# A change to a kernel

A Trainium2 kernel in raw Bass. Each change is traced through the code before it is run; then its result is given, and at the end why.

## The inputs

The reference program's inputs, by name, type and shape:

~~~text
x: float32 [50000, 128]
src: int32 [12500]
dst: int32 [12500]
edge_attr_128: float32 [12500, 128]
edge_attr_20: float32 [12500, 20]
edge_weight: float32 [12500]
L0_gnn_bn_weight: float32 [128]
L0_gnn_bn_bias: float32 [128]
L0_gnn_bn_mean: float32 [128]
L0_gnn_bn_var: float32 [128]
L0_gnn_t: float32 []
L0_gnn_W1: float32 [128, 256]
L0_gnn_b1: float32 [256]
L0_gnn_ln_weight: float32 [256]
L0_gnn_ln_bias: float32 [256]
L0_gnn_W2: float32 [256, 128]
L0_gnn_b2: float32 [128]
L1_gnn_w1: float32 [128, 128]
L1_gnn_b1: float32 [128]
L1_gnn_w2: float32 [128, 128]
L1_gnn_b2: float32 [128]
L1_gnn_gamma: float32 [128]
L1_gnn_beta: float32 [128]
L2_gnn_W_in2f: float32 [128, 128]
L2_gnn_W_f1: float32 [20, 128]
L2_gnn_b_f1: float32 [128]
L2_gnn_W_f2: float32 [128, 128]
L2_gnn_b_f2: float32 [128]
L2_gnn_W_o1: float32 [128, 128]
L2_gnn_b_o1: float32 [128]
L2_gnn_W_o2: float32 [128, 128]
L2_gnn_b_o2: float32 [128]
L3_gnn_W1l: float32 [128, 128]
L3_gnn_b1l: float32 [128]
L3_gnn_W1r: float32 [128, 128]
L3_gnn_W2l: float32 [128, 128]
L3_gnn_b2l: float32 [128]
L3_gnn_W2r: float32 [128, 128]
~~~

## The kernel

This version passes the check below. Parts that the changes do not touch are left out, as marked.

~~~python
import concourse.bass as bass
import numpy as np
from concourse import mybir
from contextlib import ExitStack
F32, BF16, I32 = mybir.dt.float32, mybir.dt.bfloat16, mybir.dt.int32
ALU, ACT, AX = mybir.AluOpType, mybir.ActivationFunctionType, mybir.AxisListType
N, E, D, RBF = 50000, 12500, 128, 20
P, R = 125, 4
G = P * R
NG, EG = N // G, E // G
SPLIT = 112
U = 4
EPS = 1e-5
NOWHERE = 100000
# ... lines 15 to 25 left out
class At:
    def __init__(self, k, c):
        self.k, self.c = k, c
        self.slot = c % U
# ... lines 30 to 37 left out
def wait(eng, sem, at, per=1, late=0, base=0):
# ... lines 39 to 58 left out
def rows(table, at, base=0):
    ap = table[bass.ds(at.n * G + base, G), :] if not at.fixed() else table[at.n * G + base:at.n * G + base + G, :]
# ... lines 61 to 67 left out
    def sem(self, name):
        self.taken.append(self.nc.alloc_semaphore(name=name))
        return self.taken[-1]
# ... lines 71 to 76 left out
def sem_list(K, name, n=U):
    return [K.sem(f"{name}{i}") for i in range(n)]
def setup(nc, K, I):
    def keep(name, shape, dt=F32):
        return K.ctx.enter_context(nc.sbuf_tensor(name, shape, dt))
    def sem(name):
        return K.sem(name)
    K.ident = keep("ident", [128, 128])
    K.eps, K.one, K.tiny = keep("eps", [128, 1]), keep("one", [128, 1]), keep("tiny", [128, 1])
    K.bn_sum, K.fold, K.bs, K.bo = keep("bn_sum", [128, 2]), keep("fold", [128, 8]), keep("bs", [128, 1]), keep("bo", [128, 1])
    K.last = keep("last", [P, EG, R])
    K.spc, K.alone = keep("spc", [128, 128]), keep("alone", [128, 128])
    K.ones3 = keep("ones3", [128, 128], BF16)
    K.ones_all = K.ones3
    K.col = {n: i for i, n in enumerate(COLS)}
    K.cols = keep("cols", [128, len(COLS)])
    K.mats = keep("mats", [128, 1920])
    K.W1c, K.W2 = K.mats[:, 0:256], K.mats[:, 256:512].rearrange("p (h n) -> p h n", h=2)
    K.wi = {n: i for i, n in enumerate(WEIGHTS)}
    K.bo2_rows = K.mats[:, 1792:1920]
    K.wf1 = keep("wf1", [RBF, 128])
    K.bias, K.bias_y = keep("bias", [128, 384], BF16), keep("bias_y", [128, 512], BF16)
    K.bias_s, K.bias_u = keep("bias_s", [128, 512], BF16), keep("bias_u", [128, 512], BF16)
    K.twice, K.cm = keep("twice", [128, 128]), keep("cm", [128, 128])
    K.same = keep("same", [128, E + 1], BF16)
    K.half, K.ob = keep("half", [128, 1]), keep("ob", [128, 1])
# ... lines 103 to 109 stand in the diff
        def tmp(name, shape, dt=F32):
            return ctx.enter_context(nc.sbuf_tensor(name, shape, dt))
        rows_ = tmp("brows", [128, 384])
        part = [tmp(f"bpart{i}", [128, 384], BF16) for i in range(3)]
        rest = [tmp(f"brest{i}", [128, 384]) for i in range(2)]
        mean, mean2 = tmp("mean_w", [128, 2]), tmp("mean_w2", [128, 4])
        fl, fl2 = tmp("fl", [P, EG, R]), tmp("fl2", [P, EG, R])
        doubled, centred = sem("doubled"), sem("centred")
        cols_in, mats_in, rows_in, idx_in, f1_in = sem("cols_in"), sem("mats_in"), sem("rows_in"), sem("idx_in"), sem("f1_in")
        consts, made, sq, split, wide, slots = sem("consts"), sem("made"), sem("sq"), sem("split"), sem("wide"), sem("slots")
        with nc.Block() as block:
# ... lines 121 to 147 left out
            def _(pool):
# ... lines 149 to 153 left out
                nc.gpsimd.iota(K.slot[:, :, :], pattern=[[G, EG], [1, R]], base=N, channel_multiplier=R).then_inc(slots, 1)
# ... lines 155 to 157 left out
            def _(dve):
                chain = [0]
                def link(ins):
                    chain[0] += 1
                    ins.then_inc(made, 1)
                    dve.wait_ge(made, chain[0])
# ... lines 164 to 166 left out
                for a, b in ((0, 256), (256, 384)):
                    link(nc.vector.reduce_sum(mean[:, 0:1], rows_[:, a:b], AX.X))
# ... lines 169 to 186 left out
                link(nc.vector.reduce_sum(mean[:, 0:1], K.W1c, AX.X))
                link(nc.vector.tensor_scalar(mean[:, 1:2], mean[:, 0:1], 1.0 / 256, None, ALU.mult))
                link(nc.vector.tensor_scalar(K.W1c, K.W1c, mean[:, 1:2], None, ALU.subtract))
                link(nc.vector.reduce_sum(mean2[:, 0:2], K.W2, AX.X))
                link(nc.vector.tensor_scalar(mean2[:, 2:4], mean2[:, 0:2], 1.0 / 128, None, ALU.mult))
                for h in range(2):
                    link(nc.vector.tensor_scalar(K.W2[:, h, :], K.W2[:, h, :], mean2[:, 2 + h:3 + h], None, ALU.subtract))
                dve.wait_ge(sq, 2)
                link(nc.vector.tensor_tensor(K.c("s0"), K.c("tmp"), K.c("bn_weight"), ALU.mult))
                link(nc.vector.tensor_tensor(K.c("o0"), K.c("s0"), K.c("bn_mean"), ALU.mult))
                link(nc.vector.tensor_tensor(K.c("o0"), K.c("bn_bias"), K.c("o0"), ALU.subtract))
                dve.wait_ge(centred, 1)
# ... lines 199 to 204 stand in the diff
                link(nc.vector.tensor_scalar(fl2[:, :, :], fl[:, :, :], float(NOWHERE), None, ALU.mult))
                link(nc.vector.tensor_tensor(K.to_d[:, :, :], K.dst, fl2[:, :, :], ALU.add))
def scatter_rows(nc, pool, table, idx, data, sem, limit):
    for g in range(EG):
        for r in range(R):
            pool.indirect_dma_start(out=table, out_offset=bass.IndirectOffsetOnAxis(ap=idx[:, g, r:r + 1], axis=0),
                                    in_=data(g, r), in_offset=None, bounds_check=limit,
                                    oob_is_err=False).then_inc(sem, 16)
def gather_rows(nc, pool, data, table, idx, sem, before=lambda g: None):
    for g in range(EG):
        before(g)
        for r in range(R):
            pool.indirect_dma_start(out=data(g, r), out_offset=None, in_=table,
                                    in_offset=bass.IndirectOffsetOnAxis(ap=idx[:, g, r:r + 1], axis=0)).then_inc(sem(g), 16)
# ... lines 219 to 224 left out
def past(eng, sem, t, per=1):
    if t >= 0:
        eng.wait_ge(sem, (t + 1) * per)
# ... lines 228 to 242 left out
class Deferred:
    def __init__(self, nc, K, ctx):
        self.nc, self.K, self.count = nc, K, 0
        self.made, self.rows_in = K.sem("df_made"), K.sem("df_rows")
        self.rows, self.rest = [ctx.enter_context(nc.sbuf_tensor(f"df_{n}", [128, 2 * D], F32)) for n in ("rows", "rest")]
        self.part = [ctx.enter_context(nc.sbuf_tensor(f"df_part{i}", [128, 2 * D], BF16)) for i in range(3)]
        self.mean = ctx.enter_context(nc.sbuf_tensor("df_mean", [128, 2], F32))
    def load(self, sp):
        sp.dma_start(self.rows[:, :], self.K.I["brows"][:, 384:640]).then_inc(self.rows_in, 16)
    def link(self, dve, ins):
        self.count += 1
        ins.then_inc(self.made, 1)
        dve.wait_ge(self.made, self.count)
    def centre(self, dve, block):
        nc, mean = self.nc, self.mean
        self.link(dve, nc.vector.reduce_sum(mean[:, 0:1], block, AX.X))
        self.link(dve, nc.vector.tensor_scalar(mean[:, 1:2], mean[:, 0:1], 1.0 / 128, None, ALU.mult))
        self.link(dve, nc.vector.tensor_scalar(block, block, mean[:, 1:2], None, ALU.subtract))
    def on_vector(self, dve, n):
        nc, K, rows, rest, part = self.nc, self.K, self.rows, self.rest, self.part
# ... lines 263 to 268 left out
        elif n == 2:
            dve.wait_ge(self.rows_in, 16)
            self.centre(dve, rows[:, 0:D])
            self.centre(dve, rows[:, D:2 * D])
            self.link(dve, nc.vector.tensor_scalar(K.cm[:, :], K.ident[:, :], 1.0, -1.0 / 128, ALU.mult, ALU.add))
        elif n == 3:
            self.link(dve, nc.vector.tensor_copy(part[0][:, :], rows[:, :]))
            self.link(dve, nc.vector.tensor_tensor(rest[:, :], rows[:, :], part[0][:, :], ALU.subtract))
            self.link(dve, nc.vector.tensor_copy(part[1][:, :], rest[:, :]))
            self.link(dve, nc.vector.tensor_tensor(rows[:, :], rest[:, :], part[1][:, :], ALU.subtract))
            self.link(dve, nc.vector.tensor_copy(part[2][:, :], rows[:, :]))
# ... lines 280 to 286 left out
def gen_all(nc, K, out):
    ctx = ExitStack()
    def sb(n, shape, dt=F32, k=2):
        return [ctx.enter_context(nc.sbuf_tensor(f"g_{n}{i}", shape, dt)) for i in range(k)]
    def sem(n):
        return K.sem(f"g_{n}")
# ... lines 293 to 297 left out
    NX = 8
# ... lines 299 to 304 left out
    with ctx:
        X = sb("x", [128, G], k=NX)
# ... lines 307 to 311 left out
        node = sb("node", [P, N // P], I32, k=1)[0]
        pen = sb("pen", [128, E], BF16, k=1)[0]
        dT = sb("dT", [128, CH + 1], I32)
        XS, XD, AT = sb("xs", [P, R, D], k=3), sb("xd", [P, R, D], k=3), sb("at", [128, G], k=3)
# ... lines 316 to 326 left out
        df = Deferred(nc, K, ctx)
        shifted = sem("shifted")
        noded, map_init, map_set, map_got = [sem(n) for n in ("noded", "map_init", "map_set", "map_got")]
        with nc.Block() as block:
            @block.gpsimd
            def _(pool):
                nc.gpsimd.iota(node[:, :], pattern=[[1, N // P]], base=0, channel_multiplier=N // P).then_inc(noded, 1)
                for g in range(EG):
                    past(pool, xsT, g - 3)
                    for r in range(R):
                        pool.indirect_dma_start(out=XS[g % 3][:, r, :], out_offset=None, in_=K.I["x"],
                                                in_offset=bass.IndirectOffsetOnAxis(ap=K.src[:, g, r:r + 1], axis=0)).then_inc(xs_in[g % 3], 16)
                    past(pool, xdT, g - 3)
                    for r in range(R):
                        pool.indirect_dma_start(out=XD[g % 3][:, r, :], out_offset=None, in_=K.I["x"],
                                                in_offset=bass.IndirectOffsetOnAxis(ap=K.dst[:, g, r:r + 1], axis=0)).then_inc(xd_in[g % 3], 16)
# ... lines 343 to 346 left out
                    for h in range(2 * g, min(2 * g + 2, EG)):
                        for r in range(R):
                            pool.indirect_dma_start(out=K.M, out_offset=bass.IndirectOffsetOnAxis(ap=K.to_d[:, h, r:r + 1], axis=0),
                                                    in_=K.slot[:, h, r:r + 1], in_offset=None, bounds_check=N - 1,
                                                    oob_is_err=False).then_inc(map_set, 16)
                    for h in range(max(0, 2 * g - 26), EG if g == EG - 1 else max(0, 2 * g - 24)):
                        for r in range(R):
                            pool.indirect_dma_start(out=K.from_[:, h, r:r + 1], out_offset=None, in_=K.M,
                                                    in_offset=bass.IndirectOffsetOnAxis(ap=K.src[:, h, r:r + 1], axis=0)).then_inc(map_got, 16)
                pool.wait_ge(map_got, 16 * EG * R)
            @block.sync
            def _(sp):
                def load(q, t):
                    past(sp, o, q - NX)
                    sp.dma_start(X[q % NX][:, :], K.I["xT"][128 * t:128 * t + 128, :]).then_inc(x_in[q % NX], 16)
# ... lines 362 to 364 left out
                def store(q):
                    kind, t = seq[q]
                    base = G * t + (N if kind == "edge" else 0)
# ... lines 368 to 370 left out
                def clear(q):
                    kind, t = seq[q]
                    move(sp, slots_of(K.acc, t, N if kind == "edge" else 0), zero[:, :], cleared)
# ... lines 374 to 383 left out
                df.load(sp)
# ... lines 385 to 389 left out
                move(sp, slots_of(K.acc, EG, N), zero[:, :], cleared)
# ... lines 391 to 395 left out
            def _(pe):
                def first(q, b):
# ... lines 398 to 415 left out
                def second(q):
                    past(pe, x1, q - 2)
                    for j in range(R):
                        nc.tensor.matmul(pO[q % 2][0:P, D * j:D * j + D], X[q % NX][:, P * j:P * j + P], K.twice[:, :], start=j == 0, stop=False)
# ... lines 420 to 431 left out
                def turn_xd(q, g):
                    past_slot(pe, xd_in, g, 64)
                    bank_free(("xd", g))
                    for j in range(R):
                        m = nc.tensor.transpose(pE[:, P * j:P * j + P], XD[g % 3][:, j, :], K.ident[0:P, 0:P])
                    m.then_inc(xdT, 1)
                uses = []
                walk(seq, [(-1, "edge", lambda q, g: uses.append(("xd", g))), (-8, "edge", lambda q, g: uses.append(("xs", g)))])
# ... lines 440 to 444 left out
                walk(seq, [(1, "all", lambda q: first(q, 0)), (-1, "edge", turn_xd), (1, "all", lambda q: first(q, 1)), (2, "all", turn_z),
                           (3, "all", second), (-8, "edge", turn_xs)])
            @block.scalar
            def _(act):
                def hidden(q):
# ... lines 450 to 455 left out
                    nc.scalar.activation(HT[q % 2][:, :], X[q % NX][:, :], ACT.Relu, bias=K.ob[:, :], scale=K.c("s0")).then_inc(hid, 1)
# ... lines 457 to 492 left out
                def own(q, g):
                    past(act, xdT, g)
                    past(act, o, q - NX)
                    nc.scalar.activation(X[q % NX][:, :], pE[:, 0:G], ACT.Identity, bias=K.half[:, :]).then_inc(xdc, 1)
# ... lines 497 to 515 left out
            def _(dve):
                def reduce(q):
                    past(dve, sq, 2 * q + 1)
                    past(dve, ls, q - 2)
                    nc.vector.reduce_sum(SS[q % 2][:, :], SQ[q % 2][:, :, :], AX.X).then_inc(red, 1)
# ... lines 521 to 526 left out
                def reduce_o(q):
                    past(dve, sqo, q)
                    past(dve, lo, q - 2)
                    nc.vector.reduce_sum(SO[q % 2][:, :], SQO[q % 2][:, :, :], AX.X).then_inc(so, 1)
# ... lines 531 to 535 left out
                def shift(q, t):
                    dve.wait_ge(x_in[q % NX], landed[q])
                    nc.vector.tensor_scalar(X[q % NX][:, :], X[q % NX][:, :], K.half[:, :], None, ALU.add).then_inc(shifted, 1)
# ... lines 539 to 605 left out
                walk(seq, [(0, "all", lambda q: df.on_vector(dve, q)), (-5, "edge", maximum), (1, "all", reduce), (-4, "edge", fall), (4, "all", reduce_o), (-1, "edge", share),
# ... lines 607 to 609 left out
class Prepared:
    def __init__(self, nc, K, bank, ctx):
        self.nc, self.K, self.bank = nc, K, bank
        self.made, self.told = K.sem("pr_made"), K.sem("pr_told")
        self.count = 0
    def link(self, dve, ins):
        self.count += 1
        ins.then_inc(self.made, 1)
        dve.wait_ge(self.made, self.count)
    def on_tensor(self, pe, n):
        nc, K, bank = self.nc, self.K, self.bank
# ... lines 621 to 627 left out
        nc, K, bank = self.nc, self.K, self.bank
# ... lines 629 to 637 left out
def gin(nc, K):
# ... lines 639 to 647 left out
    ctx = ExitStack()
    with ctx:
        def sb(n, shape, dt=F32, k=2):
            return [ctx.enter_context(nc.sbuf_tensor(f"gin_{n}{i}", shape, dt)) for i in range(k)]
        def sem(n):
            return K.sem(f"gin_{n}")
        X, HR = sb("x", [P, 2 * R, D], k=4), sb("hr", [P, 2 * R, D], k=3)
        XE, HE, XS = sb("xe", [P, R, D]), sb("he", [P, R, D]), sb("xs", [P, R, D], k=4)
        XT, UT, SUM = sb("xT", [128, G]), sb("uT", [128, G]), sb("sum", [128, G])
        SU = sb("su", [128, NQ], k=1)[0]
        QR, ACC, QD = sb("qr", [P, R * D]), sb("acc", [P, R * D]), sb("qd", [P, D], k=1)[0]
        map_, mask, neg = sb("map", [NG, G], I32, k=1)[0], sb("mask", [128, G], BF16, k=1)[0], sb("neg", [128, 128], BF16, k=1)[0]
        now, before = sb("now", [EG, G], I32, k=1)[0], sb("before", [EG, G], I32, k=1)[0]
# ... lines 661 to 663 left out
        xin, ein, got, kept, stored, stored_e = [sem_list(K, f"gin_{n}", k) for n, k in (
            ("xin", 4), ("ein", 2), ("got", 4), ("kept", 4), ("stored", 3), ("stored_e", 2))]
        xT, xs, sT, scan, u, ut, sq, acc, zeroed, hp, hr, masked, small_in, placed, made, turned, inv, totals = [sem(n) for n in (
            "xT", "xs", "sT", "scan", "u", "ut", "sq", "acc", "zeroed", "hp", "hr", "masked", "small_in", "placed", "made", "turned", "inv", "totals")]
        pr = Prepared(nc, K, pR[2], ctx)
        def rows_of(q):
            kind, t = seq[q]
            return X[t // 2 % 4][:, t % 2 * R:t % 2 * R + R, :] if kind == "node" else XE[t % 2][:, :, :]
# ... lines 672 to 674 left out
        with nc.Block() as block:
            @block.gpsimd
            def _(pool):
                nc.gpsimd.iota(place[:, :], pattern=[[1, G]], base=1, channel_multiplier=G,
                               allow_small_or_imprecise_dtypes=True).then_inc(placed, 1)
                for g in range(EG):
                    past(pool, sT, g - 4)
                    past_slot(pool, kept, g - 4, 32)
                    for r in range(R):
                        pool.indirect_dma_start(out=XS[g % 4][:, r, :], out_offset=None, in_=K.x1,
                                                in_offset=bass.IndirectOffsetOnAxis(ap=K.from_[:, g, r:r + 1], axis=0)).then_inc(got[g % 4], 16)
            @block.sync
            def _(sp):
                def load(q):
                    kind, t = seq[q]
                    if kind == "node":
                        if t % 2 == 0:
                            if t >= 8:
                                past(sp, xT, node_at[t - 7])
                            move(sp, halves(X[t // 2 % 4]), pair_of(K.x1, t // 2), xin[t // 2 % 4])
                    else:
                        if t >= 2:
                            past(sp, xT, dst_at[t - 2])
                        move(sp, flat(XE[t % 2]), slots_of(K.x1, t, N), ein[t % 2])
                def keep(q):
                    kind, g = seq[q]
                    if kind == "dst":
                        past_slot(sp, got, g, 16 * R)
                        move(sp, slots_of(K.xs1, g), flat(XS[g % 4]), kept[g % 4])
                def store(q):
                    kind, t = seq[q]
                    past(sp, hr, q)
                    if kind == "dst":
                        move(sp, slots_of(K.h, t, N), flat(HE[t % 2]), stored_e[t % 2])
# ... lines 709 to 713 left out
                for i in range(-6, NQ + 4):
                    if 0 <= i + 6 < NQ:
                        load(i + 6)
                    if 0 <= i < NQ:
                        keep(i)
# ... lines 719 to 731 left out
            def _(pe):
                def turn_s(q):
                    kind, g = seq[q]
                    if kind == "dst":
                        past_slot(pe, got, g, 16 * R)
# ... lines 737 to 751 left out
                def first(q):
# ... lines 753 to 776 left out
                for i in range(NQ + 2):
# ... lines 778 to 785 left out
                    if 0 <= i - 1 < NQ:
                        first(i - 1)
# ... lines 788 to 792 left out
            def _(act):
# ... lines 794 to 798 left out
                def square(q):
                    past(act, hp, q)
                    past(act, acc, q - 2)
# ... lines 802 to 813 left out
            def _(dve):
# ... lines 815 to 830 left out
                def add(q):
                    past(dve, sq, q)
                    past(dve, acc, q - 2)
                    past(dve, zeroed, 1)
                    nc.vector.tensor_tensor(ACC[q % 2][:, :], ACC[q % 2][:, :], QR[q % 2][:, :], ALU.add).then_inc(acc, 1)
                chain = [0]
                def link(ins):
                    chain[0] += 1
                    ins.then_inc(made, 1)
                    dve.wait_ge(made, chain[0])
# ... lines 841 to 865 left out
                nc.vector.tensor_scalar(mask[0:NG, :].rearrange("t (r p) -> t r p", r=R), map_[:, :].rearrange("t (p r) -> t r p", r=R),
                                        N - 0.5, None, ALU.is_gt).then_inc(masked, 1)
# ... lines 868 to 879 left out
                nc.vector.reduce_sum(K.bn_sum[:, 0:1], SU[:, :], AX.X).then_inc(totals, 1)
                past(dve, acc, NQ - 1)
                nc.vector.tensor_tensor(ACC[0][:, :], ACC[0][:, :], ACC[1][:, :], ALU.add).then_inc(totals, 1)
                past(dve, totals, 1)
                nc.vector.reduce_sum(QD[:, :], ACC[0][:, :].rearrange("p (r d) -> p d r", r=R), AX.X).then_inc(totals, 1)
# ... lines 885 to 887 left out
class Fold:
    def __init__(self, nc, K, pm, pa):
        self.nc, self.K, self.pm, self.pa = nc, K, pm, pa
        self.made, self.sq, self.e, self.ln, self.pc, self.hm = [K.sem(f"bn_{n}") for n in ("made", "sq", "e", "ln", "pc", "hm")]
        self.c = [K.fold[:, i:i + 1] for i in range(8)]
    def on_vector(self, dve):
        nc, K, c, n = self.nc, self.K, self.c, 1.0 / N
        chain = [0]
        def link(ins):
            chain[0] += 1
            ins.then_inc(self.made, 1)
            dve.wait_ge(self.made, chain[0])
# ... lines 900 to 917 left out
        nc, K, c = self.nc, self.K, self.c
# ... lines 919 to 928 left out
        nc, K = self.nc, self.K
# ... lines 930 to 932 left out
class Scaled:
    def __init__(self, nc, K, name, ctx, width=D):
        self.nc, self.K, self.width = nc, K, width
        self.sq_rows = ctx.enter_context(nc.sbuf_tensor(f"{name}_sq", [P, R, width], F32))
        self.s, self.l, self.r = [[ctx.enter_context(nc.sbuf_tensor(f"{name}_{n}{i}", [P, R], F32)) for i in range(2)] for n in "slr"]
# ... lines 938 to 942 left out
    def reduce(self, dve, k):
        past(dve, self.squared, k)
        past(dve, self.logged, k - 2)
        self.nc.vector.reduce_sum(self.s[k % 2][:, :], self.sq_rows[:, :, :], AX.X).then_inc(self.summed, 1)
# ... lines 947 to 967 left out
class Pairs:
    def __init__(self, nc, K, name, ctx):
        self.nc, self.K = nc, K
        self.sq_rows = ctx.enter_context(nc.sbuf_tensor(f"{name}_sq", [P, 2 * R, D], F32))
        self.s, self.l, self.r = [[ctx.enter_context(nc.sbuf_tensor(f"{name}_{n}{i}", [P, 2 * R], F32)) for i in range(2)] for n in "slr"]
# ... lines 973 to 977 left out
    def reduce(self, dve, k):
        past(dve, self.squared, k)
        past(dve, self.logged, k - 2)
        self.nc.vector.reduce_sum(self.s[k % 2][:, :], self.sq_rows[:, :, :], AX.X).then_inc(self.summed, 1)
# ... lines 982 to 996 left out
class Nodes:
    def __init__(self, nc, K, out, name, ctx, first, count, banks, outs=3):
        def sb(n, shape, dt=F32, k=2):
            return [ctx.enter_context(nc.sbuf_tensor(f"{name}_{n}{i}", shape, dt)) for i in range(k)]
        def sem(n):
            return K.sem(f"{name}_{n}")
        self.nc, self.K, self.table, self.begin, self.count = nc, K, out, first, count
        self.pH, self.pA, self.pX, self.pU, self.pC = banks
        self.outs = outs
        self.X, self.H, self.OUT = [sb(n, [P, 2 * R, D], k=k) for n, k in (("x", 3), ("h", 3), ("out", outs))]
# ... lines 1007 to 1015 left out
    def load(self, sp, k):
        if k < self.count:
# ... lines 1018 to 1020 left out
            move(sp, halves(self.X[k % 3]), pair_of(self.K.x1, self.begin + k), self.xin[k % 3])
# ... lines 1022 to 1116 left out
    def residual(self, dve, k, h):
        if k < self.count:
# ... lines 1119 to 1122 left out
            self.nc.vector.scalar_tensor_tensor(out=self.half(self.A[k % 2], h), in0=self.half(self.X[k % 3], h), scalar=2.0,
# ... lines 1124 to 1153 left out
class LateNodes(Nodes):
    def __init__(self, nc, K, out, name, ctx, first, count, banks):
        super().__init__(nc, K, out, name, ctx, first, count, banks, 2)
        self.WAS = [ctx.enter_context(nc.sbuf_tensor(f"{name}_was{i}", [P, 2 * R, D], F32)) for i in range(2)]
        self.SET = [ctx.enter_context(nc.sbuf_tensor(f"{name}_set{i}", [P, 2 * R], I32)) for i in range(2)]
# ... lines 1159 to 1191 left out
def nodes_alone(nc, K, out, count, side, ahead):
    ctx = ExitStack()
    with ctx:
        n = Nodes(nc, K, out, "al", ctx, 0, count, (K.ps[0], K.ps[1:3], K.ps[3:5], K.ps[5], K.pairs[3]))
        with nc.Block() as block:
# ... lines 1197 to 1206 left out
            @block.tensor
            def _(pe):
                nodes_on_pe(n, pe)
            @block.scalar
            def _(act):
                nc.scalar.preload_act_table_set("natural_log_exp_and_others")
                nodes_on_act(n, act)
            @block.vector
            def _(dve):
                steps(count, [(1, on(n.apply_a, dve)), (1, on(n.add_alone, dve)), (3, on(n.apply_c, dve)), (0, on(n.residual, dve, 0)),
                              (1, on(n.reduce_b, dve)), (0, on(n.residual, dve, 1)), (1, on(n.apply_b, dve)), (0, on(n.reduce_a, dve)),
                              (2, on(n.reduce_c, dve))])
def edges_first(nc, K, CR, rounds, got_h):
    name, last = "ef", EG - 1
    ctx = ExitStack()
    with ctx:
        def sb(n, shape, dt=F32, k=2):
            return [ctx.enter_context(nc.sbuf_tensor(f"{name}_{n}{i}", shape, dt)) for i in range(k)]
        def sem(n):
            return K.sem(f"{name}_{n}")
        X, H = sb("x", [P, R, D], k=3), sb("h", [P, R, D], k=3)
        F, EW, SR = sb("f", [RBF, G], k=3), sb("ew", [128, G], k=4), sb("sr", [P, G], I32, k=4)
        BT, XT, AB, SP, WT, SUM, MT = [sb(n, [128, G]) for n in ("bT", "x2T", "ab", "sp", "wT", "sum", "mT")]
        A, X2, MR, SEL = sb("a", [P, R, D]), sb("x2", [P, R, D], k=3), sb("mr", [P, R, D]), sb("sel", [P, R, G])
        RM = sb("rm", [P, R])
        SC, FR, CNT, DL = [sb(n, [P, EG, R], k=1)[0] for n in ("sc", "fr", "cnt", "dl")]
        order = ctx.enter_context(nc.sbuf_tensor("ef_order", [P, R, G], F32))
        trash = ctx.enter_context(nc.sbuf_tensor("ef_trash", [P, R], F32))
        inside, diff = [ctx.enter_context(nc.sbuf_tensor(n, [P, EG, R], F32)) for n in ("ef_inside", "ef_diff")]
        na = Scaled(nc, K, f"{name}_na", ctx)
        pT, pB, pX, pH, pG, pW, pM, pC = K.ps
        bn = Fold(nc, K, pC, pM)
        xin, fin, sin, kept = [sem_list(K, f"{name}_{n}", k) for n, k in (("xin", 3), ("fin", 3), ("sin", 4), ("kept", 3))]
        (hT, bt, back, a, rm, x2, x2T, xt, hp, scan, g1, ab, e1, l1, rl, sp_, wp, wt, mt, mT, mr, sc, sel, dl, df, fi, cp, cr, tr, added,
         rows_a, rows_b) = [sem(n) for n in (
            "hT", "bt", "back", "a", "rm", "x2", "x2T", "xt", "hp", "scan", "g1", "ab", "e1", "l1", "rl", "sp", "wp", "wt", "mt", "mT", "mr",
            "sc", "sel", "dl", "df", "fi", "cp", "cr", "tr", "added", "rows_a", "rows_b")]
        with nc.Block() as block:
            @block.gpsimd
            def _(pool):
                nc.gpsimd.memset(order[:, :, :], 1.0).then_inc(tr, 1)
                pool.wait_ge(tr, 1)
                nc.gpsimd.affine_select(out=order[:, :, :], in_=order[:, :, :], compare_op=ALU.is_ge, fill=0.0, base=0,
                                        pattern=[[P, R], [-1, G]], channel_multiplier=1).then_inc(tr, 1)
                nc.gpsimd.iota(trash[:, :], pattern=[[P, R]], base=N + E, channel_multiplier=1,
                               allow_small_or_imprecise_dtypes=True).then_inc(tr, 1)
                for k in range(rounds):
                    past(pool, cr, k)
                    past(pool, fi, k)
                    past(pool, added, k - 1, 16 * R)
                    sum_round(pool, K, CR, last - k, added)
                    if k >= 1:
                        h_rows(pool, K, CR, last - k + 1, got_h)
                past(pool, added, rounds - 1, 16 * R)
            @block.sync
            def _(sp):
                def load(k):
                    g = last - k
                    past(sp, a, k - 3)
                    past(sp, hT, k - 3)
                    move(sp, flat(H[k % 3]), slots_of(K.h, g, N), xin[k % 3])
                    move(sp, flat(X[k % 3]), slots_of(K.x1, g, N), xin[k % 3])
# ... lines 1269 to 1271 left out
                    past(sp, sel, k - 4)
                    sp.dma_start(EW[k % 4][:, :], K.I["ew"][g:g + 1, :].to_broadcast([128, G])).then_inc(sin[k % 4], 16)
                    sp.dma_start(SR[k % 4][:, :], K.I["srow"][g:g + 1, :].to_broadcast([P, G])).then_inc(sin[k % 4], 16)
                def keep(k):
                    past(sp, x2, k)
                    move(sp, slots_of(K.x2d, last - k), flat(X2[k % 3]), kept[k % 3])
                for i in range(EG + 3):
                    if i < EG:
                        load(i)
                    if i >= 3:
                        keep(i - 3)
# ... lines 1283 to 1285 left out
            def _(pe):
# ... lines 1287 to 1308 left out
                def first(k):
# ... lines 1310 to 1325 left out
                def combine(k):
                    past(pe, mr, k)
                    past(pe, sel, k)
                    past(pe, cr, k - 1)
# ... lines 1330 to 1333 left out
                    m.then_inc(cp, 1)
                bn.on_tensor(pe)
                steps(EG, [(0, turn), (0, first), (1, second), (1, turn_x2), (2, turn_m), (0, turn_back), (1, project), (2, combine)])
            @block.scalar
            def _(act):
# ... lines 1339 to 1355 left out
                def log(k):
                    past(act, e1, k)
                    nc.scalar.activation(AB[k % 2][:, :], AB[k % 2][:, :], ACT.Ln, bias=K.one[:, :]).then_inc(l1, 1)
                def positive(k):
                    past(act, g1, k)
                    past(act, wp, k - 2)
                    nc.scalar.activation(SP[k % 2][:, :], pG[:, 0:G], ACT.Relu, bias=K.c("bf1")).then_inc(rl, 1)
                def rows_m(k):
                    past(act, mT, k)
                    past(act, cp, k - 2)
                    nc.scalar.activation(flat(MR[k % 2]), pM[0:P, :], ACT.Copy).then_inc(mr, 1)
                def keep_c(k):
                    past(act, cp, k)
                    nc.scalar.activation(CR[:, last - k, :], pC[0:P, :], ACT.Copy).then_inc(cr, 1)
                nc.scalar.preload_act_table_set("natural_log_exp_and_others")
                bn.on_scalar(act)
                steps(EG, [(1, na.log_of(act)), (1, lambda k: na.exp(act, k, rm)), (0, relu_b), (3, keep_c), (0, size), (0, positive),
                           (1, copy_x2), (0, expo), (2, rows_m), (0, lambda k: na.square(act, k, flat(A[k % 2]), a)), (0, log)])
            @block.vector
            def _(dve):
                def residual(k):
                    past(dve, back, k)
                    past_slot(dve, xin, k, 64)
                    past(dve, x2, k - 2)
                    nc.vector.scalar_tensor_tensor(out=A[k % 2][:, :, :], in0=X[k % 3][:, :, :], scalar=2.0, in1=banked(pB),
                                                   op0=ALU.mult, op1=ALU.add).then_inc(a, 1)
                def only_last(k):
                    past(dve, na.root, k)
                    past(dve, x2, k - 2)
                    nc.vector.tensor_tensor(RM[k % 2][:, :], na.r[k % 2][:, :], K.last[:, last - k, :], ALU.mult).then_inc(rm, 1)
# ... lines 1386 to 1390 left out
                def sums(k):
# ... lines 1392 to 1394 left out
                    c = G * (last - k)
# ... lines 1396 to 1413 left out
                def select(k):
                    i, g = k % 2, last - k
                    past_slot(dve, sin, k, 32)
                    past(dve, cp, k - 2)
# ... lines 1418 to 1421 left out
                    m.then_inc(sel, 1)
                def indices(n, lo, hi):
                    trashed = trash[:, :].rearrange("p (o r) -> p o r", o=1).to_broadcast([P, hi - lo, R])
                    past(dve, sel, last - lo)
                    nc.vector.tensor_tensor(DL[:, lo:hi, :], trashed, FR[:, lo:hi, :], ALU.subtract).then_inc(dl, 1)
                    past(dve, dl, n)
                    nc.vector.scalar_tensor_tensor(out=DL[:, lo:hi, :], in0=CNT[:, lo:hi, :], scalar=1.5, in1=DL[:, lo:hi, :],
                                                   op0=ALU.is_gt, op1=ALU.mult).then_inc(df, 1)
                    past(dve, df, n)
                    nc.vector.tensor_tensor(K.first[:, lo:hi, :], DL[:, lo:hi, :], FR[:, lo:hi, :], ALU.add).then_inc(fi, 1)
                def indices_of(k):
                    if k < rounds:
                        indices(k, last - k, last - k + 1)
                bn.on_vector(dve)
                dve.wait_ge(tr, 3)
                nc.vector.tensor_scalar(SC[:, :, :], K.src, 1.0, None, ALU.mult).then_inc(sc, 1)
                nc.vector.tensor_scalar(FR[:, :, :], K.from_[:, :, :], 1.0, None, ALU.mult).then_inc(sc, 1)
                dve.wait_ge(sc, 2)
                steps(EG, [(1, only_last), (2, indices_of), (1, apply), (1, select), (1, weights), (0, residual), (1, sums),
                           (0, na.reduce_of(dve)), (0, soft), (1, product)])
                indices(rounds, 0, EG - rounds)
                past(dve, fi, rounds)
                nc.vector.tensor_tensor(diff[:, :, :], K.from_[:, :, :], K.slot[:, :, :], ALU.subtract).then_inc(rows_a, 1)
                nc.vector.tensor_scalar(inside[:, :, :], K.from_[:, :, :], N - 0.5, None, ALU.is_gt).then_inc(rows_a, 1)
                dve.wait_ge(rows_a, 2)
                nc.vector.scalar_tensor_tensor(out=diff[:, :, :], in0=diff[:, :, :], scalar=float(E), in1=inside[:, :, :],
                                               op0=ALU.add, op1=ALU.mult).then_inc(rows_a, 1)
                dve.wait_ge(rows_a, 3)
                nc.vector.scalar_tensor_tensor(out=K.of_h3[:, :, :], in0=K.slot[:, :, :], scalar=float(N), in1=diff[:, :, :],
                                               op0=ALU.subtract, op1=ALU.add).then_inc(rows_b, 1)
                dve.wait_ge(rows_b, 1)
def sum_round(pool, K, CR, g, added):
    for r in range(R):
        pool.indirect_dma_start(out=K.acc, out_offset=bass.IndirectOffsetOnAxis(ap=K.first[:, g, r:r + 1], axis=0),
                                in_=CR[:, g, r * D:r * D + D], in_offset=None, compute_op=ALU.add).then_inc(added, 16)
def h_rows(pool, K, CR, m, got_h):
    for r in range(R):
        pool.indirect_dma_start(out=CR[:, m, r * D:r * D + D], out_offset=None, in_=K.h,
                                in_offset=bass.IndirectOffsetOnAxis(ap=K.from_[:, m, r:r + 1], axis=0)).then_inc(got_h, 16)
def sums_and_gather(K, CR, rounds, added, got_h, ins):
    def side(pool):
        h_rows(pool, K, CR, EG - rounds, got_h)
        for i, k in enumerate(range(rounds, EG)):
            past(pool, added, i - 1, 16 * R)
            sum_round(pool, K, CR, EG - 1 - k, added)
            if i >= 1:
                h_rows(pool, K, CR, EG - k, got_h)
        past(pool, added, EG - rounds - 1, 16 * R)
        h_rows(pool, K, CR, 0, got_h)
        for k in range(4):
            ins.get(pool, k)
        pool.wait_ge(got_h, 16 * R * EG)
    def ahead(sp):
        sp.wait_ge(added, 16 * R * (EG - rounds))
        for k in range(3):
            if k < 2:
                ins.load(sp, k)
            ins.load_d(sp, k)
# ... lines 1480 to 1489 stand in the diff
        return self.CR[:, k, :].rearrange("p (r d) -> p r d", r=R)
    def load(self, sp, k):
        move(sp, flat(self.X[k % 2]), slots_of(self.K.xs1, k), self.xin[k % 2])
    def load_d(self, sp, k):
        move(sp, flat(self.XD[k % 3]), slots_of(self.K.x2d, k), self.din[k % 3])
        move(sp, flat(self.YD[k % 3]), slots_of(self.K.acc, k, N), self.din[k % 3])
# ... lines 1496 to 1503 stand in the diff
    with ctx:
        def sb(n, shape, dt=F32, k=2):
            return [ctx.enter_context(nc.sbuf_tensor(f"{name}_{n}{i}", shape, dt)) for i in range(k)]
        def sem(n):
            return K.sem(f"{name}_{n}")
        X, Y, XD, YD = ins.X, ins.Y, ins.XD, ins.YD
        xin, din, got, IV = ins.xin, ins.din, ins.got, ins.IV
        K.taken += xin + din + got
        BT, YT, YTD = sb("bT", [128, G]), sb("yT", [128, G]), sb("ydT", [128, G])
        A, B, BD, C = sb("a", [P, R, D]), sb("b", [P, R, D], k=3), sb("bd", [P, R, D], k=3), ins.slot
# ... lines 1514 to 1516 left out
        HR, HRD = sb("hr", [P, R, D]), sb("hrd", [P, R, D])
# ... lines 1518 to 1520 left out
        kept_s, kept_d, kept_x, kept_t = [sem_list(K, f"em_{n}", 3) for n in ("kept_s", "kept_d", "kept_x", "kept_t")]
# ... lines 1522 to 1525 left out
            "bk", "hr", "bkd", "hrd", "cs", "done")]
        with nc.Block() as block:
            @block.gpsimd
            def _(pool):
                def get(k):
                    if k >= 4:
                        past(pool, yT, k - 4)
                        ins.get(pool, k)
                def put(k):
# ... lines 1535 to 1542 stand in the diff
                    pool.wait_ge(sent[i], 16 * R * ((EG - i + 3) // 4))
            @block.sync
            def _(sp):
                def load(k):
                    past(sp, a, k - 2)
                    if k >= 2:
                        ins.load(sp, k)
                def load_d(k):
                    past(sp, bd, k - 3)
                    past(sp, ydT, k - 3)
                    past(sp, me, k - 3)
                    if k >= 3:
                        ins.load_d(sp, k)
# ... lines 1556 to 1574 left out
            def _(pe):
                def turn(k):
                    past(pe, ydt, k - 1)
                    for j in range(R):
                        m = nc.tensor.transpose(pT[:, P * j:P * j + P], ins.slot(k)[:, j, :], K.ident[0:P, 0:P])
                    m.then_inc(hT, 1)
                def turn_y(k):
                    past(pe, bt, k)
                    past_slot(pe, got, k, 16 * R)
                    for j in range(R):
                        m = nc.tensor.transpose(pT[:, P * j:P * j + P], Y[k % 4][:, j, :], K.ident[0:P, 0:P])
                    m.then_inc(yT, 1)
                def turn_yd(k):
                    past_slot(pe, din, k, 80)
                    past(pe, yt, k)
                    for j in range(R):
                        m = nc.tensor.transpose(pT[:, P * j:P * j + P], YD[k % 3][:, j, :], K.ident[0:P, 0:P])
# ... lines 1592 to 1598 left out
                def first(k):
# ... lines 1600 to 1665 left out
                steps(EG, [(1, update_d), (0, turn), (2, back_hd), (0, turn_y), (0, turn_back), (1, turn_x3), (0, first),
# ... lines 1667 to 1733 left out
            def _(dve):
                def residual(k):
# ... lines 1736 to 1738 left out
                    nc.vector.scalar_tensor_tensor(out=A[k % 2][:, :, :], in0=X[k % 2][:, :, :], scalar=2.0, in1=banked(pB),
# ... lines 1740 to 1769 left out
                def join_d(k):
# ... lines 1771 to 1774 left out
                    nc.vector.tensor_tensor(BD[k % 3][:, :, :], XD[k % 3][:, :, :], banked(pO), ALU.add).then_inc(bd, 1)
# ... lines 1776 to 1793 left out
                def apply_c(k):
                    past(dve, nc_.root, k)
                    past(dve, hT, k)
                    nc.vector.tensor_tensor(C(k), banked(pC), nc_.times(k), ALU.mult).then_inc(done, 1)
# ... lines 1798 to 1800 left out
def edges_last(nc, K, out):
    name = "el"
    ctx = ExitStack()
    with ctx:
        def sb(n, shape, dt=F32, k=2):
            return [ctx.enter_context(nc.sbuf_tensor(f"{name}_{n}{i}", shape, dt)) for i in range(k)]
        def sem(n):
            return K.sem(f"{name}_{n}")
        n = LateNodes(nc, K, out, "lt", ctx, NG // 2 - LATE, LATE, (K.ps[0], K.ps[1:3], K.ps[3:5], K.ps[5], K.pairs[3]))
        NH = EG - 1
        H, XD = sb("h", [P, R, D], k=NH), sb("xd", [P, R, D], k=3)
        HT, SUM, ME, IV, HTD = sb("hT", [128, G]), sb("sum", [128, G]), sb("me", [128, G]), sb("iv", [128, G]), sb("hdT", [128, G], k=3)
        C = sb("c", [P, R, D], k=3)
        norm = Scaled(nc, K, f"{name}_n", ctx)
        pT, pC = K.ps[1:3], K.ps[3:5]
        got, din, sent = sem_list(K, "el_got", NH), sem_list(K, "el_din", 3), sem_list(K, "el_sent", 3)
        hT, ht, scan, me, cs, c, done = [sem(n) for n in ("hT", "ht", "scan", "me", "cs", "c", "done")]
        with nc.Block() as block:
            @block.gpsimd
            def _(pool):
                def get(k):
                    past(pool, hT, k - NH)
                    for r in range(R):
                        pool.indirect_dma_start(out=H[k % NH][:, r, :], out_offset=None, in_=K.h3,
                                                in_offset=bass.IndirectOffsetOnAxis(ap=K.of_h3[:, k, r:r + 1], axis=0)).then_inc(got[k % NH], 16)
                def put(k):
                    past(pool, done, k)
                    for r in range(R):
                        pool.indirect_dma_start(out=out, out_offset=bass.IndirectOffsetOnAxis(ap=K.to_d[:, k, r:r + 1], axis=0),
                                                in_=C[k % 3][:, r, :], in_offset=None, bounds_check=N - 1,
# ... lines 1831 to 1839 left out
            def _(sp):
                def load(k):
# ... lines 1842 to 1844 left out
                    move(sp, flat(XD[k % 3]), slots_of(K.x3d, k), din[k % 3])
# ... lines 1846 to 1856 left out
            def _(pe):
                def turn(k):
                    past_slot(pe, got, k, 16 * R)
# ... lines 1860 to 1879 left out
            def _(act):
# ... lines 1881 to 1886 left out
                steps(EG, [(1, lambda k: norm.square(act, k, flat(C[k % 3]), c)), (0, copy), (1, norm.log_of(act)),
                           (1, lambda k: norm.exp(act, k, done))])
            @block.vector
            def _(dve):
# ... lines 1891 to 1901 left out
                def residual(k):
                    past(dve, cs, k)
                    past_slot(dve, sent, k - 3, 16 * R)
                    nc.vector.tensor_tensor(C[k % 3][:, :, :], XD[k % 3][:, :, :], banked(pC[k % 2]), ALU.add).then_inc(c, 1)
                def apply(k):
                    past(dve, norm.root, k)
                    nc.vector.tensor_tensor(C[k % 3][:, :, :], C[k % 3][:, :, :], norm.times(k), ALU.mult).then_inc(done, 1)
# ... lines 1909 to 1912 left out
def program(nc, I, out):
    K = Kit(nc)
    K.I = I
    K.ctx = ExitStack()
    with K.ctx:
        K.pairs = [K.ctx.enter_context(nc.psum_tensor(f"banks{i}", [128, 1024], F32)) for i in range(4)]
        K.ps = [K.pairs[i // 2][:, 512 * (i % 2):512 * (i % 2) + 512] for i in range(8)]
        K.M = nc.dram_tensor("row_of", [N, 1], I32).ap()
        K.acc = nc.dram_tensor("acc", [N + E + G, D], F32).ap()
        K.x1 = nc.dram_tensor("x1", [N + E, D], F32).ap()
        K.h = nc.dram_tensor("h", [N + E, D], F32).ap()
        K.xs1, K.x2d, K.x3d = [nc.dram_tensor(n, [E, D], F32).ap() for n in ("x1_of_src", "x2_of_dst", "x3_of_dst")]
        K.h3 = nc.dram_tensor("h3", [2 * E, D], F32).ap()
        K.h3dT = nc.dram_tensor("h3_of_dst_T", [EG * 128, G], F32).ap()
        K.inv = nc.dram_tensor("inverse_count", [EG, G], F32).ap()
        setup(nc, K, I)
        K.end_phase()
        def sem(n):
            return K.sem(n)
        gen_all(nc, K, out)
        K.end_phase()
# ... lines 1934 to 1945 stand in the diff
        K.end_phase()
        edges_middle(nc, K, out, ins)
        K.end_phase()
        big.close()
        edges_last(nc, K, out)
        K.end_phase()
def laid_out(inputs):
    a = {k: np.asarray(v) for k, v in inputs.items()}
    vec = {"g0": a["L0_gnn_ln_weight"][0:128], "g1": a["L0_gnn_ln_weight"][128:256], "c0": a["L0_gnn_ln_bias"][0:128],
# ... lines 1955 to 1963 left out
    out = {
# ... lines 1965 to 1970 left out
        "cols": np.stack([a[k] if k else vec[n] for n, k in VECS], axis=1),
        "mats": np.concatenate(mats, axis=1),
        "brows": np.broadcast_to(np.concatenate(brows), (128, 640)),
        "idx": np.concatenate([by_slot(a["src"].astype(np.int32)), by_slot(dst), by_slot(np.concatenate([dst[1:], end]))], axis=1),
# ... lines 1975 to 1991 left out
~~~

## The check

Each version is built for the chip and then run in the instruction-level simulator with its race detector on. The run must end, and the outputs must be finite and agree with the reference within bounds. A version can fail by a data race, a semaphore race, a deadlock, NaN or inf, wrong values, a read of memory that it has not written, or a refusal by the build. The simulator fills memory that was never written with NaN and refuses most reads of bytes that still belong to an earlier tile.

## Change 1, to the kernel above

~~~diff
--- before.py
+++ after.py
@@ -103,7 +103,9 @@
     K.b2c, K.b1s, K.b1d = [keep(n, [128, 1]) for n in ("b2c", "b1s", "b1d")]
     idx = keep("idx", [P, 3, EG, R], I32)
     K.src, K.dst, nxt = idx[:, 0], idx[:, 1], idx[:, 2]
-    K.from_, K.first, K.of_h3, K.to_d, K.slot = [keep(n, [P, EG, R], I32) for n in ("from_", "first_", "of_h3", "to_d", "d_slot")]
+    K.of_h3, K.to_d, K.slot = [keep(n, [P, EG, R], I32) for n in ("of_h3", "to_d", "d_slot")]
+    K.from_all, K.first_all = [keep(n, [128, EG, R], I32) for n in ("from_", "first_")]
+    K.from_, K.first = K.from_all[0:P], K.first_all[0:P]
     K.c = lambda n: K.cols[:, K.col[n]:K.col[n] + 1]
     K.W = lambda n: K.mats[:, 512 + 128 * K.wi[n]:640 + 128 * K.wi[n]]
     with ExitStack() as ctx:
@@ -199,6 +201,8 @@
                 link(nc.vector.tensor_scalar(K.half[:, :], K.ps[0][:, 0:1], 0.25, None, ALU.mult))
                 link(nc.vector.tensor_tensor(K.ob[:, :], K.c("s0"), K.half[:, :], ALU.mult))
                 link(nc.vector.tensor_tensor(K.ob[:, :], K.c("o0"), K.ob[:, :], ALU.subtract))
+                link(nc.vector.memset(K.from_all[:, :, :], 0))
+                link(nc.vector.memset(K.first_all[:, :, :], NOWHERE))
                 dve.wait_ge(idx_in, 16)
                 link(nc.vector.tensor_tensor(fl[:, :, :], K.dst, nxt, ALU.is_equal))
                 link(nc.vector.tensor_scalar(K.last[:, :, :], fl[:, :, :], -1.0, 1.0, ALU.mult, ALU.add))
@@ -1480,10 +1484,11 @@
     return side, ahead
 class Inputs:
     def __init__(self, nc, K, CR, ctx):
-        def sb(n, k):
-            return [ctx.enter_context(nc.sbuf_tensor(f"em_{n}{i}", [P, R, D], F32)) for i in range(k)]
-        self.K, self.CR = K, CR
-        self.X, self.XD, self.YD, self.Y = sb("x", 2), sb("xd", 3), sb("yd", 3), sb("y", 4)
+        def sb(n, k, rows=P):
+            return [ctx.enter_context(nc.sbuf_tensor(f"em_{n}{i}", [rows, R, D], F32)) for i in range(k)]
+        self.K, self.CR_all, self.CR = K, CR, CR[0:P]
+        self.X, self.XD, self.YD, self.Y_all = sb("x", 2), sb("xd", 3), sb("yd", 3), sb("y", 4, 128)
+        self.Y = [y[0:P] for y in self.Y_all]
         self.IV = [ctx.enter_context(nc.sbuf_tensor(f"em_iv{i}", [128, G], F32)) for i in range(3)]
         self.xin, self.din, self.got = K.lasting("em_xin", 2), K.lasting("em_din", 3), K.lasting("em_got", 4)
     def slot(self, k):
@@ -1496,8 +1501,8 @@
         sp.dma_start(self.IV[k % 3][:, :], self.K.inv[k:k + 1, :].to_broadcast([128, G])).then_inc(self.din[k % 3], 16)
     def get(self, pool, k):
         for r in range(R):
-            pool.indirect_dma_start(out=self.Y[k % 4][:, r, :], out_offset=None, in_=self.K.acc,
-                                    in_offset=bass.IndirectOffsetOnAxis(ap=self.K.from_[:, k, r:r + 1], axis=0)).then_inc(self.got[k % 4], 16)
+            pool.indirect_dma_start(out=self.Y_all[k % 4][:, r, :], out_offset=None, in_=self.K.acc,
+                                    in_offset=bass.IndirectOffsetOnAxis(ap=self.K.from_all[:, k, r:r + 1], axis=0)).then_inc(self.got[k % 4], 16)
 def edges_middle(nc, K, out, ins):
     name = "em"
     ctx = ExitStack()
@@ -1535,8 +1540,8 @@
                     past(pool, done, k)
                     past_slot(pool, sent, k - 1, 16 * R)
                     for r in range(R):
-                        pool.indirect_dma_start(out=out, out_offset=bass.IndirectOffsetOnAxis(ap=K.first[:, k, r:r + 1], axis=0),
-                                                in_=C(k)[:, r, :], in_offset=None, bounds_check=N - 1,
+                        pool.indirect_dma_start(out=out, out_offset=bass.IndirectOffsetOnAxis(ap=K.first_all[:, k, r:r + 1], axis=0),
+                                                in_=ins.CR_all[:, k, r * D:r * D + D], in_offset=None, bounds_check=N - 1,
                                                 oob_is_err=False).then_inc(sent[k % 4], 16)
                 steps(EG, [(0, get), (5, put)])
                 for i in range(4):
@@ -1934,12 +1939,13 @@
         gin(nc, K)
         K.end_phase()
         big = ExitStack()
-        CR = big.enter_context(nc.sbuf_tensor("combined", [P, EG, R * D], F32))
+        CR_all = big.enter_context(nc.sbuf_tensor("combined", [128, EG, R * D], F32))
+        CR = CR_all[0:P]
         ROUNDS, PAIRS = 10, NG // 2 - LATE
         got_h = K.lasting("h_got", 1)[0]
         edges_first(nc, K, CR, ROUNDS, got_h)
         K.end_phase()
-        ins = Inputs(nc, K, CR, big)
+        ins = Inputs(nc, K, CR_all, big)
         side, ahead = sums_and_gather(K, CR, ROUNDS, sem("added"), got_h, ins)
         nodes_alone(nc, K, out, PAIRS, side, ahead)
         K.taken.append(got_h)
~~~

### Trace

1. The hunks, in the diff's order.
   - Setup names: `K.from_`/`K.first` change from [125, 25, 4] int32 tensors to views `[0:P]` of [128, 25, 4] tensors `from_all`/`first_all`.
   - Setup vector chain: two memsets, 0 into `from_all` and 100000 into `first_all`, each through `link` (semaphore `made`).
   - `Inputs`: `CR` becomes a view of `CR_all`; the four `Y` buffers become [128, 4, 128] with 125-row views.
   - `get`: each gather covers 128 rows of `Y_all`, indexed by `from_all`, on semaphore `got`.
   - `put`: each scatter takes 128 rows of `CR_all`, indexed by `first_all`, on semaphore `sent`.
   - `program`: "combined" becomes [128, 25, 512]; `edges_first` and `sums_and_gather` get `CR_all[0:P]`.

2. Sizes. E = 12500 and G = 500 give EG = 25. Bytes per partition stay the same: 400 for each index tensor, 51200 for combined, 2048 for each `Y`. The allocator reserves a tensor's bytes on all 128 partitions whatever its row count, so three more rows cost nothing, and no other live tensor can sit on rows 125 to 127 of those bytes.

3. Can the views be used as before? `idx[:, 0]` already indexes a tensor with fewer subscripts than dimensions, so `K.from_all[0:P]` has a precedent. The view is then cut as `K.from_[:, h, r:r + 1]`, `K.first[:, lo:hi, :]` and `CR[:, g, r * D:r * D + D]`, all three-subscript slices of a 3-D pattern that starts at partition 0. `slot(k)` returns `self.CR[:, k, :].rearrange(...)`, still 125 rows.

4. Who writes the index tensors, and in what order? The memsets run in the setup block. Rows 0 to 124 of `from_` are written later, by the `map_got` gathers in `gen_all`, after `K.end_phase()`. Rows 0 to 124 of `first` are written by `indices` in `edges_first`. Every such writer uses a 125-row view, so rows 125 to 127 keep 0 and 100000. The value 100000 is below 2^24, so it is exact as fp32 and as int32. A VectorE memset into SBUF is legal, and `link` waits for each one before the next instruction.

5. Does the chain count still hold? `link` increments `chain[0]` and waits for that number, so two more links move later values by 2 consistently. The printed waits on `made` are in `link`. Lines 121 to 147 are left out, and any absolute wait on `made` there cannot be judged.

6. The gather, k = 0. Rows 125 to 127 read row 0 of `K.acc`. That row exists, and the accumulator is cleared for the node slots in `gen_all`. Could an accumulating scatter still be in flight on row 0? In `sums_and_gather` the last round has i = 14, and `past(pool, added, EG - rounds - 1, 16 * R)` waits for 15 * 64 = 960 before `ins.get(pool, k)`. The ten rounds of `edges_first` were waited for by `past(pool, added, rounds - 1, 16 * R)`. The reads of row 0 therefore follow every accumulate.

7. Reuse of `Y_all`, k = 4 (slot 0) and k = 24 (slot 0). `get` waits `past(pool, yT, k - 4)`. The tensor engine signals `yT` after `past_slot(pe, got, k, 16 * R)`, so the previous four gathers of that slot have fully landed, the three extra rows among them. The Trainium skill's DMA page says that only the full count of 16 shows that all data has landed; the count here is 64 for four DMAs, waited for in full. Each DMA still adds 16 whether it has 125 or 128 rows, so `got` and `sent` totals stand. The transposes read `Y[k % 4][:, j, :]`, the 125-row view, with `K.ident[0:P, 0:P]`; the extra rows never enter a matmul.

8. The scatter, k = 0, 12, 24. The old source `C(k)[:, r, :]` is row block k, columns 128r to 128r+127 of `CR`. The new source `ins.CR_all[:, k, r * D:r * D + D]` names the same bytes on rows 0 to 124. `pool.wait_ge`-style order comes from `past(pool, done, k)`, after `apply_c` has written `C(k)`. Indices on rows 125 to 127 are 100000, above `bounds_check=N - 1` = 49999, and `oob_is_err=False` drops them. Nothing from those rows reaches `out`.

9. But who writes rows 125 to 127 of `CR_all` before the scatter names them? `keep_c` writes `CR[:, last - k, :]` from `pC[0:P, :]`, `h_rows` gathers into 125 rows, and `apply_c` writes 125. No printed line writes the last three rows, so they hold NaN or an earlier phase's leftovers. The question is whether a dropped row counts as a read. A dropped row has no destination and carries no value anywhere; the Trainium skill does not say whether its source is fetched. If the simulator examines the whole source operand before applying the bounds, this is the place where it would stop. This suspicion stays partly open, as no printed line fills those rows.

10. Do those rows collide with another access? No writer touches rows 125 to 127 of combined within the phase, and phases are split by `K.end_phase()`. The race side of the widened read is covered by `done`.

11. Values: rows 0 to 124 get the same indices and data as before in `get` and `put`. Apart from the two added links, waits and loop trips are unchanged, so no new cycle among the engines appears.

12. Weighing. The order, counts, space and values all hold. The riskiest new access is the scatter's read of the unwritten rows 125 to 127 of `CR_all`; the index 100000 with `bounds_check=N - 1` and `oob_is_err=False` keeps them from being moved. The forecast is a pass, with a read of unwritten memory as the main alternative.

Verdict before the run: it passes the check (chance of passing: 60 in 100).

### Result

The version read memory that it had not written, or went out of bounds.

~~~text
RuntimeError: Attempt to read data for sbuf tensor combined (id: 162) accessed memory that's potentially conflicting with
  - g_x0 (line 294, 
~~~

## Trying a fix

Step 9 found it: `put` reads rows 125 to 127 of `combined`, which nothing writes in its lifetime, so the bytes still count as those of `g_x0`. The message is cut after "line 294, ". A fill before `edges_first` covers every block ahead of all other writers.

~~~diff
--- before.py
+++ after.py
@@ -1942,4 +1942,11 @@
         CR_all = big.enter_context(nc.sbuf_tensor("combined", [128, EG, R * D], F32))
         CR = CR_all[0:P]
+        filled = sem("combined_filled")
+        with nc.Block() as block:
+            @block.vector
+            def _(dve):
+                nc.vector.memset(CR_all[:, :, :], 0.0).then_inc(filled, 1)
+                dve.wait_ge(filled, 1)
+        K.end_phase()
         ROUNDS, PAIRS = 10, NG // 2 - LATE
         got_h = K.lasting("h_got", 1)[0]
~~~

The memset writes all 128 rows of the 51200 bytes per partition, so each scatter of `put` reads written bytes, and the index 100000 still drops the extra rows. No tensor is added. The new risks are one more semaphore and one more phase, which has to put the fill before `keep_c` and `h_rows`, as likely happens between the other phases. A later fault may have been hidden, but none shows in the printed lines. Chance of passing: 86 in 100.

The patched version passed the check.

The run confirms that with the fill every scatter of `put` passes the check; the patched version was not run on a chip. "nothing writes" rests on the printed lines; a left-out writer was only guessed away. The fault is cured, with more order than needed: zeros also cover rows 0 to 124, and the extra phase makes all of `edges_first` wait for the fill. A fill of rows 96 to 127 inside `edges_first`, waited for before `keep_c` and `h_rows`, should be enough.

## Why change 1 failed

The deciding rule comes from the check: the simulator refuses most reads of bytes that still belong to an earlier tile. The refused read and the passing run with one new write show that it covers the source of a row whose index is out of bounds. Before the change `in_=C(k)[:, r, :]` stopped at row 124, so every row read had been written. On a chip the stale rows would go nowhere if dropped, as the code intends; harm is unlikely but not run. The fill then changes nothing that reaches `out`; it gives the widened read written bytes.

The trace in hindsight. Step 9 found the place and step 12 let it go: the index "keeps them from being moved". That bounds the destination, while the check concerns the source operand. The forecast assumed that a dropped row does not count as a read. The stated check, together with 125-row writers and a 128-row `in_=`, made this failure the safer forecast; that the source of a dropped row counts as read was settled only by the run.

Step 2 is beside the point here: "combined" is allocated after `gen_all` has released its buffers, so its bytes can have a former owner. Steps 6, 8 and 10 hold, and the patched version leaves the scatter, its indices and its counts as they were.

To carry over. When a DMA operand is widened over padding rows, find a write to those rows of the source, under that tensor's name, before the first read; an out-of-bounds index that drops the row at the destination does not exempt its source from the simulator's check.
